# Mixed network of attention, expert layers and a selective scan

A Trainium2 kernel in raw Bass, and a series of changes to it. Each change is traced through the code, then its result is given.

`experts` splits float32 operands into a float32r high part and a remainder, and `three` sums three matmul products into PSUM. Each unit `n`, one (set, 512-token group, lot) triple, passes through four engines: the tensor engine forms gate and up products and, where shares are used, a share product at `k == 0`, ScalarE applies Silu and copies `hid_high`, VectorE multiplies by the share, where used, and by up, Pool subtracts to get `hid_rest`, and `down` accumulates into `out_ps`. `gate_ps`, `acted` and `hidden` have two slots, `hid_high` and `hid_rest` three, and `share_ps` and `up_ps` one each. Counting semaphores such as `gate_ready`, `acted`, `weighted`, `hidden`, `hidden_high`, `hidden_rest` and `down_done` order the engines. A barrier after every turn clears them.

## The inputs

The reference program's inputs, by name, type and shape:

~~~text
L0_attn_a_x: float32 [8, 256, 128]
L0_attn_a_ln1_g: float32 [128]
L0_attn_a_ln1_b: float32 [128]
L0_attn_a_w_qkv: float32 [128, 384]
L0_attn_a_b_qkv: float32 [384]
L0_attn_a_w_out: float32 [128, 128]
L0_attn_a_b_out: float32 [128]
L0_attn_a_ln2_g: float32 [128]
L0_attn_a_ln2_b: float32 [128]
L0_attn_a_w1: float32 [128, 512]
L0_attn_a_b1: float32 [512]
L0_attn_a_w2: float32 [512, 128]
L0_attn_a_b2: float32 [128]
L0_attn_b_rms1_w: float32 [128]
L0_attn_b_rms2_w: float32 [128]
L0_attn_b_in_proj_w: float32 [128, 512]
L0_attn_b_conv_w: float32 [256, 1, 4]
L0_attn_b_conv_b: float32 [256]
L0_attn_b_x_proj_w: float32 [256, 96]
L0_attn_b_dt_proj_w: float32 [64, 256]
L0_attn_b_dt_proj_b: float32 [256]
L0_attn_b_A_log: float32 [256, 16]
L0_attn_b_D_skip: float32 [256]
L0_attn_b_out_proj_w: float32 [256, 128]
L0_attn_b_router_w: float32 [128, 8]
L0_attn_b_Wg: float32 [8, 128, 512]
L0_attn_b_Wu: float32 [8, 128, 512]
L0_attn_b_Wd: float32 [8, 512, 128]
L0_ffn_wqkv: float32 [2, 128, 1536]
L0_ffn_q_scale: float32 [2, 64]
L0_ffn_k_scale: float32 [2, 64]
L0_ffn_wo: float32 [2, 512, 128]
L0_ffn_ln_g: float32 [2, 128]
L0_ffn_ln_b: float32 [2, 128]
L0_ffn_w1: float32 [2, 128, 682]
L0_ffn_b1: float32 [2, 682]
L0_ffn_w2: float32 [2, 341, 128]
L0_ffn_b2: float32 [2, 128]
L1_attn_a_Wq: float32 [128, 128]
L1_attn_a_bq: float32 [128]
L1_attn_a_Wk: float32 [128, 128]
L1_attn_a_bk: float32 [128]
L1_attn_a_Wv: float32 [128, 128]
L1_attn_a_bv: float32 [128]
L1_attn_a_Wo: float32 [128, 128]
L1_attn_a_bo: float32 [128]
L1_attn_b_pos_embed: float32 [4, 256, 128]
L1_attn_b_W_Q: float32 [16, 128, 64]
L1_attn_b_b_Q: float32 [16, 64]
L1_attn_b_W_K: float32 [16, 128, 64]
L1_attn_b_b_K: float32 [16, 64]
L1_attn_b_W_V: float32 [16, 128, 64]
L1_attn_b_b_V: float32 [16, 64]
L1_attn_b_W_O: float32 [16, 64, 128]
L1_attn_b_b_O: float32 [128]
L1_ffn_gate_w: float32 [16, 128]
L1_ffn_gate_bias: float32 [16]
L1_ffn_gate_proj: float32 [16, 176, 128]
L1_ffn_up_proj: float32 [16, 176, 128]
L1_ffn_down_proj: float32 [16, 128, 176]
L1_ffn_shared_gate_w: float32 [352, 128]
L1_ffn_shared_up_w: float32 [352, 128]
L1_ffn_shared_down_w: float32 [128, 352]
~~~

## The kernel

This version passes the check below. Parts that the changes do not touch are left out, as marked.

~~~python
from collections import namedtuple
from contextlib import ExitStack
import numpy as np
import concourse.bass as bass
from concourse import mybir
F32 = mybir.dt.float32
BF16 = mybir.dt.bfloat16
F32R = mybir.dt.float32r
ALU = mybir.AluOpType
ACT = mybir.ActivationFunctionType
AX = mybir.AxisListType.X
P = 128
SEQS, LEN = 8, 256
TOK = SEQS * LEN
GROUP = 512
TILES = TOK // P
EPS = 1e-5
MASKED = -1e30
A_HEADS, A_DIM = 16, 8
F_HEADS, F_DIM = 8, 64
D_HEADS, D_DIM = 16, 64
HID_F, HIDP_F = 341, 384
N_EXP, FFN = 8, 512
E2, I2, SHARED = 16, 176, 352
ROUTED = E2 * I2
LOTS2 = -(-(ROUTED + SHARED) // P)
D_INNER, STATE, DT_RANK = 256, 16, 64
COLS = {
# ... lines 29 to 57 left out
class Net:
    def __init__(self, nc, ctx):
        self.nc, self.ctx, self.sets, self.tensors = nc, ctx, {}, 0
    def sbuf(self, name, shape, dt=F32, ctx=None):
        self.tensors += 1
        return (ctx or self.ctx).enter_context(self.nc.sbuf_tensor(f"{name}_{self.tensors}", shape, dt))
    def psum(self, name, shape, ctx):
        self.tensors += 1
        return ctx.enter_context(self.nc.psum_tensor(f"{name}_{self.tensors}", shape, F32))
    def signals(self, kind, names):
        if kind not in self.sets:
            got = [self.ctx.enter_context(self.nc.semaphore(f"{kind}_{n}")) for n in names]
# ... lines 70 to 90 left out
        def cut(t, c):
            return t[:, c * GROUP:(c + 1) * GROUP]
        with nc.Block(no_gpsimd_drain=True) as block:
            @block.gpsimd
            def _(pool):
                if shift:
                    half = P // 2
                    by_seq = moved[half:P, :].rearrange("p (s t) -> p s t", s=SEQS)
                    src_seq = src[half:P, :].rearrange("p (s t) -> p s t", s=SEQS)
                    pool.tensor_copy(moved[0:half, :], src[0:half, :]).then_inc(s.shifted, 1)
                    pool.memset(by_seq[:, :, 0:1], 0.0).then_inc(s.shifted, 1)
                    pool.tensor_copy(by_seq[:, :, 1:LEN], src_seq[:, :, 0:LEN - 1]).then_inc(s.shifted, 1)
            @block.tensor
            def _(pe):
                if shift:
                    pe.wait_ge(s.shifted, 3)
                if not root_mean_square:
                    for c in range(chunks):
                        pe.matmul(mean_ps[:, c, :], ones, cut(moved, c), start=True, stop=True)\
                          .then_inc(s.mean_ready, 1)
                for c in range(chunks):
                    pe.wait_ge(s.squared, c + 1)
                    pe.matmul(var_ps[:, c, :], ones, cut(squared, c), start=True, stop=True)\
                      .then_inc(s.var_ready, 1)
            @block.scalar
            def _(act):
                order = Order(act, s.act_steps)
                nc.scalar.preload_act_table_set("natural_log_exp_and_others")
                for c in range(chunks):
                    if not root_mean_square:
                        act.wait_ge(s.centred, c + 1)
                    act.activation(cut(squared, c), cut(centred, c), ACT.Square).then_inc(s.squared, 1)
                for c in range(chunks):
                    act.wait_ge(s.var_ready, c + 1)
                    order.step(act.activation(cut(std, c), var_ps[:, c, :], ACT.Ln, bias=net.w("k", "eps")))
                    act.activation(cut(std, c), cut(std, c), ACT.Exp, scale=-0.5).then_inc(s.std_ready, 1)
            @block.vector
            def _(dve):
                if shift:
                    dve.wait_ge(s.shifted, 3)
                if not root_mean_square:
                    for c in range(chunks):
                        dve.wait_ge(s.mean_ready, c + 1)
                        dve.tensor_tensor(cut(centred, c), cut(moved, c), mean_ps[:, c, :], ALU.subtract)\
                           .then_inc(s.centred, 1)
                    dve.wait_ge(s.centred, chunks)
                order = Order(dve, s.steps)
                for c in range(chunks):
                    dve.wait_ge(s.std_ready, c + 1)
                    done = dve.tensor_tensor(cut(dst, c), cut(centred, c), cut(std, c), ALU.mult)
                    if gain is not None:
                        order.step(done)
                        if bias is None:
                            dve.tensor_scalar(cut(dst, c), cut(dst, c), gain, None, ALU.mult)
                        else:
                            dve.tensor_scalar(cut(dst, c), cut(dst, c), gain, bias, ALU.mult, ALU.add)
        nc.all_engine_barrier(sems_to_clear=span(s))
def mlp(net, src, dst, chunks, func, out_bias=None, also=None, shares=None):
# ... lines 149 to 163 left out
    with ExitStack() as ctx:
# ... lines 165 to 174 left out
        n_share = shares.shape[0] if shares is not None else 0
        def down(pe, c):
            pe.wait_ge(s.hidden_ready, c + 1)
            rows = chunks[c]["rows"]
            pe.matmul(out_ps[:, :], chunks[c]["down"], hidden[0:rows, c % 2, :],
                      start=(c == 0), stop=(c == n_chunks - 1)).then_inc(s.down_done, 1)
        with nc.Fori(0, TOK // GROUP) as i:
            with nc.Block(no_gpsimd_drain=True) as block:
                @block.tensor
                def _(pe):
                    pe.wait_ge(s.x_ready, 1)
                    for c, lot in enumerate(chunks):
                        rows, b = lot["rows"], c % 2
                        if c >= 2:
                            pe.wait_ge(s.act_done if gated else s.hidden_ready, c - 1)
                        pe.matmul(gate_ps[0:rows, b, :], lot["gate"], xin[:, :], start=True, stop=True)\
                          .then_inc(s.gate_ready, 1)
                        if gated:
                            if c >= 2:
                                pe.wait_ge(s.hidden_ready, c - 1)
                            k = numbers[c]
                            if k is not None and (c == 0 or numbers[c - 1] != k):
                                if k >= 2:
                                    pe.wait_ge(s.hidden_ready, last_chunk[k - 2] + 1)
                                pe.matmul(share_ps[:, k % 2, :], matrices[k], share_in[0:n_share, :],
                                          start=True, stop=True)
                            pe.matmul(up_ps[0:rows, b, :], lot["up"], xin[:, :], start=True, stop=True)\
                              .then_inc(s.up_ready, 1)
                        if c >= 1:
                            down(pe, c - 1)
                    down(pe, n_chunks - 1)
                @block.scalar
                def _(act):
                    for c, lot in enumerate(chunks):
                        rows, b = lot["rows"], c % 2
                        act.wait_ge(s.gate_ready, c + 1)
                        bias = lot.get("gate_bias")
                        more = {} if bias is None else {"bias": bias}
                        if gated:
                            if c >= 2:
                                act.wait_ge(s.hidden_ready, c - 1)
                            act.activation(acted[0:rows, b, :], gate_ps[0:rows, b, :], func, **more)\
                               .then_inc(s.act_done, 1)
                        else:
                            if c >= 2:
                                act.wait_ge(s.down_done, c - 1)
                            act.activation(hidden[0:rows, b, :], gate_ps[0:rows, b, :], func, **more)\
                               .then_inc(s.hidden_ready, 1)
                @block.vector
                def _(dve):
# ... lines 225 to 228 left out
                    if gated:
                        for c, lot in enumerate(chunks):
                            rows, b = lot["rows"], c % 2
                            dve.wait_ge(s.act_done, c + 1)
                            dve.wait_ge(s.up_ready, c + 1)
                            left = acted[0:rows, b, :]
                            if numbers[c] is not None:
# ... lines 236 to 238 left out
                            if c >= 2:
                                dve.wait_ge(s.down_done, c - 1)
                            out = hidden[0:rows, b, :]
                            if lot.get("up_bias") is not None:
# ... lines 243 to 245 left out
                            else:
                                dve.tensor_tensor(out, left, up_ps[0:rows, b, :], ALU.mult)\
                                   .then_inc(s.hidden_ready, 1)
                    dve.wait_ge(s.down_done, n_chunks)
                    here = dst[:, bass.ds(i * GROUP, GROUP)]
                    if out_bias is not None:
# ... lines 252 to 256 left out
                                                     also[:, bass.ds(i * GROUP, GROUP)], ALU.add))
                    dve.tensor_tensor(here, here, total[:, :], ALU.add)
            nc.all_engine_barrier(sems_to_clear=span(s))
def experts(net, src, dst, group, phases, share_high, share_rest, also=None):
    nc = net.nc
    s = net.signals("exp", [
        "zeroed", "opened", "high_done", "rest_done", "w_high", "w_rest", "gate_ready", "up_ready", "share_ready", "acted",
        "weighted", "hidden", "hidden_high", "hidden_rest", "down_done", "added"])
    groups = TOK // GROUP
    W = 3 * P
    n_exp = share_high.shape[0]
    most = max(lots for _, _, lots, _ in phases)
    with ExitStack() as ctx:
        x_high = net.sbuf("e_xh", [P, TOK], F32R, ctx=ctx)
        x_rest = net.sbuf("e_xr", [P, TOK], F32R, ctx=ctx)
        w_high = net.sbuf("e_wh", [P, 2, most, W], F32R, ctx=ctx)
        w_rest = net.sbuf("e_wr", [P, 2, most, W], F32R, ctx=ctx)
        spread = net.sbuf("e_spread", [n_exp, 2, P], F32R, ctx=ctx)
        acted = net.sbuf("e_acted", [P, 2, GROUP], ctx=ctx)
        hidden = net.sbuf("e_hidden", [P, 2, GROUP], ctx=ctx)
        hid_high = net.sbuf("e_hh", [P, 3, GROUP], F32R, ctx=ctx)
        hid_rest = net.sbuf("e_hr", [P, 3, GROUP], F32R, ctx=ctx)
        zeros = net.sbuf("e_zeros", [P, GROUP], BF16, ctx=ctx)
        gate_ps = net.psum("e_gate", [P, 2, GROUP], ctx)
        up_ps = net.psum("e_up", [P, GROUP], ctx)
        share_ps = net.psum("e_share", [P, GROUP], ctx)
        out_ps = net.psum("e_out", [P, groups, GROUP], ctx)
        def cut(t, g):
            return t[:, g * GROUP:(g + 1) * GROUP]
        def zero_sum(pe, start):
            for g in range(groups):
                last = pe.matmul(out_ps[:, g, :], zeros[:, 0:P], zeros[:, :], start=start, stop=not start)
            return last
        def three(pe, out, w, wr, x, xr, start, stop):
            pe.matmul(out, w, x, start=start, stop=False)
            pe.matmul(out, w, xr, start=False, stop=False)
            return pe.matmul(out, wr, x, start=False, stop=stop)
        with nc.Block(no_gpsimd_drain=True) as block:
            @block.gpsimd
            def _(pool):
                pool.memset(zeros[:, :], 0.0).then_inc(s.zeroed, 1)
            @block.tensor
            def _(pe):
                pe.wait_ge(s.zeroed, 1)
                zero_sum(pe, True)
            @block.scalar
            def _(act):
                for g in range(groups):
                    act.activation(cut(x_high, g), cut(src, g), ACT.Copy).then_inc(s.high_done, 1)
            @block.vector
            def _(dve):
                for g in range(groups):
                    dve.wait_ge(s.high_done, g + 1)
                    dve.tensor_tensor(cut(x_rest, g), cut(src, g), cut(x_high, g).bitcast(F32), ALU.subtract)
        nc.all_engine_barrier(sems_to_clear=span(s))
        first_lot = 0
        for turns, sets, lots, share_of in phases:
            units = [(e, g, k) for e in range(sets) for g in range(groups) for k in range(lots)]
            N = len(units)
            per_set = groups * lots
            def weights_of(i, e, first_lot=first_lot, sets=sets, lots=lots):
                w = net.w(group, "w")[:, (first_lot + e * lots) * W:]
                return w[:, bass.ds(i * (sets * lots * W), lots * W)]
            def turn(i):
                with nc.Block(no_gpsimd_drain=True) as block:
                    @block.tensor
                    def _(pe):
                        def down(n):
                            e, g, k = units[n]
                            pe.wait_ge(s.hidden_rest, n + 1)
                            b, h = e % 2, n % 3
                            three(pe, out_ps[:, g, :], w_high[:, b, k, 2 * P:], w_rest[:, b, k, 2 * P:],
                                  hid_high[:, h, :], hid_rest[:, h, :], False, False).then_inc(s.down_done, 1)
                        for n, (e, g, k) in enumerate(units):
                            b = e % 2
                            if n % per_set == 0:
                                pe.wait_ge(s.w_high, e + 1)
                                pe.wait_ge(s.w_rest, e + 1)
                            if n >= 2:
                                pe.wait_ge(s.acted, n - 1)
                            three(pe, gate_ps[:, n % 2, :], w_high[:, b, k, 0:P], w_rest[:, b, k, 0:P],
                                  cut(x_high, g), cut(x_rest, g), True, True).then_inc(s.gate_ready, 1)
                            if n >= 3:
                                down(n - 3)
                            if share_of is not None and k == 0:
                                if n >= 1:
                                    pe.wait_ge(s.weighted, n)
                                pe.matmul(share_ps[:, :], spread[:, b, :], cut(share_high, g),
                                          start=True, stop=False)
                                pe.matmul(share_ps[:, :], spread[:, b, :], cut(share_rest, g),
                                          start=False, stop=True).then_inc(s.share_ready, 1)
                            if n >= 1:
                                pe.wait_ge(s.hidden, n)
                            three(pe, up_ps[:, :], w_high[:, b, k, P:2 * P], w_rest[:, b, k, P:2 * P],
                                  cut(x_high, g), cut(x_rest, g), True, True).then_inc(s.up_ready, 1)
                        for n in range(max(0, N - 3), N):
                            down(n)
                    @block.scalar
                    def _(act):
                        def take_weights(e):
                            if e >= 2:
                                act.wait_ge(s.down_done, (e - 1) * per_set)
                            if share_of is not None:
                                act.activation(spread[:, e % 2, :], share_of(i, e), ACT.Copy)
                            act.activation(w_high[:, e % 2, 0:lots, :].rearrange("p k w -> p (k w)"),
                                           weights_of(i, e), ACT.Copy).then_inc(s.w_high, 1)
                        def high(n):
                            act.wait_ge(s.hidden, n + 1)
                            if n >= 3:
                                act.wait_ge(s.down_done, n - 2)
                            act.activation(hid_high[:, n % 3, :], hidden[:, n % 2, :], ACT.Copy)\
                               .then_inc(s.hidden_high, 1)
                        take_weights(0)
                        for n, (e, g, k) in enumerate(units):
                            act.wait_ge(s.gate_ready, n + 1)
                            if n >= 2:
                                act.wait_ge(s.hidden, n - 1)
                            act.activation(acted[:, n % 2, :], gate_ps[:, n % 2, :], ACT.Silu)\
                               .then_inc(s.acted, 1)
                            if n >= 1:
                                high(n - 1)
                            if n % per_set == 2 and e + 1 < sets:
                                take_weights(e + 1)
                        high(N - 1)
                    @block.gpsimd
                    def _(pool):
                        def rest_weights(e):
                            pool.wait_ge(s.w_high, e + 1)
                            pool.tensor_tensor(w_rest[:, e % 2, 0:lots, :].rearrange("p k w -> p (k w)"),
                                               weights_of(i, e),
                                               w_high[:, e % 2, 0:lots, :].rearrange("p k w -> p (k w)").bitcast(F32),
                                               ALU.subtract).then_inc(s.w_rest, 1)
                        rest_weights(0)
                        for n, (e, g, k) in enumerate(units):
                            pool.wait_ge(s.hidden_high, n + 1)
                            pool.tensor_tensor(hid_rest[:, n % 3, :], hidden[:, n % 2, :],
                                               hid_high[:, n % 3, :].bitcast(F32), ALU.subtract)\
                                .then_inc(s.hidden_rest, 1)
                            if n % per_set == 1 and e + 1 < sets:
                                rest_weights(e + 1)
                    @block.vector
                    def _(dve):
                        for n, (e, g, k) in enumerate(units):
                            dve.wait_ge(s.acted, n + 1)
                            if share_of is not None:
                                dve.wait_ge(s.share_ready, n // lots + 1)
                                dve.tensor_tensor(acted[:, n % 2, :], acted[:, n % 2, :], share_ps[:, :], ALU.mult)\
                                   .then_inc(s.weighted, 1)
                                dve.wait_ge(s.weighted, n + 1)
                            dve.wait_ge(s.up_ready, n + 1)
                            if n >= 2:
                                dve.wait_ge(s.hidden_rest, n - 1)
                            dve.tensor_tensor(hidden[:, n % 2, :], acted[:, n % 2, :], up_ps[:, :], ALU.mult)\
                               .then_inc(s.hidden, 1)
                nc.all_engine_barrier(sems_to_clear=span(s))
            if turns > 1:
# ... lines 413 to 417 left out
        with nc.Block(no_gpsimd_drain=True) as block:
            @block.tensor
            def _(pe):
                zero_sum(pe, False).then_inc(s.opened, 1)
            @block.gpsimd
            def _(pool):
                if also is not None:
                    for g in range(groups):
                        pool.tensor_tensor(cut(dst, g), cut(dst, g), cut(also, g), ALU.add).then_inc(s.added, 1)
            @block.vector
            def _(dve):
                dve.wait_ge(s.opened, 1)
                for g in range(groups):
                    if also is not None:
                        dve.wait_ge(s.added, g + 1)
                    dve.tensor_tensor(cut(dst, g), cut(dst, g), out_ps[:, g, :], ALU.add)
        nc.all_engine_barrier(sems_to_clear=span(s))
def gate(net, src, high, rest, experts):
    nc = net.nc
    E, T = experts, TILES
    s = net.signals("gate", ["logits_ready", "scored", "steps", "chosen", "turned", "copied", "act_steps"])
    weights = net.w("m", "router") if E == N_EXP else net.w("g", "gate")
    with ExitStack() as ctx:
# ... lines 441 to 465 left out
        with nc.Block(no_gpsimd_drain=True) as block:
            @block.tensor
            def _(pe):
                for t in range(T):
                    last = pe.matmul(logits[:, t, :], src[:, t * P:(t + 1) * P], weights, start=True, stop=True)
                last.then_inc(s.logits_ready, 1)
                pe.wait_ge(s.chosen, 1)
                for t in range(T):
                    last = pe.transpose(turned[:, t * P:(t + 1) * P], x[:, t, :], net.w("k", "ident"))
                last.then_inc(s.turned, 1)
            @block.scalar
            def _(act):
                if E == N_EXP:
                    act.wait_ge(s.steps, 2)
                    act.activation(y[:, :, :], x[:, :, :], ACT.Exp).then_inc(s.scored, 1)
                else:
                    act.wait_ge(s.logits_ready, 1)
                    act.activation(y[:, :, :], logits[:, :, :], ACT.Sigmoid).then_inc(s.scored, 1)
                act.wait_ge(s.turned, 1)
                act.activation(high[:, :], turned[:, :], ACT.Copy).then_inc(s.copied, 1)
            @block.vector
            def _(dve):
# ... lines 488 to 530 left out
def attention(net, kind, src, dst, mask, scale, wq, wk, wv, wo, bq=None, bk=None, bv=None, bo=None,
              q_gain=None, k_gain=None):
    nc = net.nc
    small = kind in ("bucket", "window")
    rotary = kind == "local"
    heads = {"bucket": A_HEADS, "window": A_HEADS, "local": F_HEADS, "causal": D_HEADS}[kind]
    dim = A_DIM if small else D_DIM
    width = heads * dim
    parts = width // P
    seqs = 2
    pairs = heads // 2
    units = seqs * pairs
    all_heads = 2 * units
    lag = 2 if rotary else 1
    lot = P // dim
    lots = all_heads // lot
# ... lines 547 to 576 left out
                uses["out", closes(lot_at(h, 2))] = len(uses) + 1
            if j == 0 and rotary and 1 <= t <= units:
                uses["squares", t - 1] = len(uses) + 1
    with ExitStack() as ctx:
        xs = net.sbuf("t_x", [P, seqs, LEN], ctx=ctx)
        qk = net.sbuf("t_qk", [P, 3, 2, LEN], ctx=ctx)
        v_sb = net.sbuf("t_v", [P, seqs, 2, width], ctx=ctx)
        k_one = net.sbuf("t_kone", [P, 3, 2, LEN], ctx=ctx) if small else None
        probs = net.sbuf("t_probs", [P, 3, 384], ctx=ctx)
        turned = net.sbuf("t_turned", [P, 3, 384], ctx=ctx)
        neg_max = net.sbuf("t_negmax", [P, all_heads, 2], ctx=ctx)
        sums = net.sbuf("t_sums", [P, all_heads, 2], ctx=ctx)
        zero_key = net.sbuf("t_zero", [P, all_heads], ctx=ctx)
        o_sb = net.sbuf("t_o", [P, 2, 2, P], ctx=ctx)
        o_t = net.sbuf("t_ot", [P, seqs, parts, LEN], ctx=ctx)
        if rotary:
            raw = net.sbuf("t_raw", [P, 2, 2 * LEN], ctx=ctx)
            sq = net.sbuf("t_sq", [P, 2, 2 * LEN], ctx=ctx)
            cosd = net.sbuf("t_cos", [P, 2, 2 * LEN], ctx=ctx)
            sind = net.sbuf("t_sin", [P, 2, 2 * LEN], ctx=ctx)
            size = sq
# ... lines 598 to 601 left out
        op = net.psum("t_op", [P, 2, 512], ctx)
        ident = net.w("k", "ident")
        def head_q(h, tile):
            u, j = h // 2, h % 2
            cut = slice(tile * P, (tile + 1) * P)
            if small:
                return qk[:, u // pairs, 0, cut]
            return qk[64 * j:64 * j + 64, u % 3, 0, cut]
        def head_k(h, tiles):
            u, j = h // 2, h % 2
            cut = slice(tiles[0] * P, (tiles[-1] + 1) * P)
            if small:
                return k_one[:, u % 3, j, cut]
            return qk[64 * j:64 * j + 64, u % 3, 1, cut]
        with nc.Fori(0, SEQS // seqs) as i:
            with nc.Block(no_gpsimd_drain=True) as block:
                @block.tensor
                def _(pe):
# ... lines 620 to 622 left out
                    def project(u):
                        r, c = u // pairs, 0 if small else u % pairs
                        if projected(u) > 1:
                            pe.wait_ge(s.raw_ready if rotary else s.proj_read if small else s.qk_done,
                                       projected(u) - 1)
                        for n, wt in enumerate((wq, wk)):
                            last = pe.matmul(proj_ps[:, n, :], wt[:, c * P:(c + 1) * P], xs[:, r, :],
                                             start=True, stop=True)
                        last.then_inc(s.proj_ready, 1)
                    def project_v(u):
                        r, n = u // pairs, v_piece(u)
# ... lines 634 to 637 left out
                    def scores(h):
# ... lines 639 to 645 left out
                        for q, ks, at in segs:
                            last = pe.matmul(sc[:, h % 2, at:at + P * len(ks)], head_q(h, q), head_k(h, ks),
                                             start=False, stop=(q == 1))
                        last.then_inc(s.scores_ready, 1)
                    def turn(h):
                        pe.wait_ge(s.probs_ready, h + 1)
                        if h >= 2:
                            pe.wait_ge(s.turned_read, h - 1)
                        for n in range(3):
                            last = pe.transpose(tp[:, h % 2, n * P:(n + 1) * P],
                                                probs[:, h % 3, n * P:(n + 1) * P], ident)
                        last.then_inc(s.turned, 1)
                    def mix(h):
                        r, hr, g, j = h // heads, h % heads, h // lot, h % lot
                        pe.wait_ge(s.turned_read, h + 1)
                        piece = 2 * (hr * dim // v_w) + 1
                        pe.wait_ge(s.side_read, uses["v", r * pairs + piece])
                        if j == 0 and g >= 2:
                            pe.wait_ge(s.out_copied, g - 1)
                        for q, ks, at0 in segs:
                            for n, k in enumerate(ks):
                                at = at0 + P * n
                                last = pe.matmul(op[:, g % 2, q * P + j * dim:q * P + (j + 1) * dim],
                                                 turned[:, h % 3, at:at + P],
                                                 v_sb[:, r, k, hr * dim:(hr + 1) * dim],
                                                 start=(n == 0), stop=(n == len(ks) - 1))
                        last.then_inc(s.mixed, 1)
                    def turn_out(g):
                        pe.wait_ge(s.out_scaled, g + 1)
                        for q in range(2):
                            last = pe.transpose(op[:, g % 2, 256 + q * P:256 + (q + 1) * P], o_sb[:, g % 2, q, :],
                                                ident)
                        last.then_inc(s.out_turned, 1)
                    def project_out(r):
                        pe.wait_ge(s.out_copied, (r + 1) * lots // seqs)
                        side(("out", r))
                        for c in range(parts):
                            last = pe.matmul(side_ps[:, 0:LEN], wo[:, c * P:(c + 1) * P], o_t[:, r, c, :],
                                             start=(c == 0), stop=(c == parts - 1))
                        last.then_inc(s.side_ready, 1)
                    pe.wait_ge(s.x_ready, 1)
                    for t in range(turns):
                        if t < units:
                            if projects(t):
# ... lines 690 to 715 left out
                def _(act):
                    order = Order(act, s.act_steps)
                    nc.scalar.preload_act_table_set("natural_log_exp_and_others")
                    for t in range(turns):
# ... lines 720 to 731 left out
                        for j, h in enumerate((2 * (t - lag), 2 * (t - lag) + 1)):
                            if 0 <= h < all_heads:
# ... lines 734 to 736 left out
                                for n, (q, ks, at) in enumerate(segs):
                                    w = P * len(ks)
                                    last = act.activation(probs[:, h % 3, at:at + w], sc[:, h % 2, at:at + w],
                                                          ACT.Exp, bias=neg_max[:, h, n:n + 1],
                                                          accum_out=sums[:, h, n:n + 1])
                                last.then_inc(s.probs_ready, 1)
                                if kind == "bucket" and h % lot == lot - 1:
                                    act.activation(zero_key[:, h + 1 - lot:h + 1], neg_max[:, h + 1 - lot:h + 1, 0],
# ... lines 745 to 753 left out
                def _(pool):
                    if rotary:
                        for t in range(units + 1):
                            if t < units:
                                pool.wait_ge(s.raw_ready, t + 1)
                                if t >= 2:
                                    pool.wait_ge(s.sum_ready, t - 1)
                                pool.tensor_tensor(cosd[:, t % 2, :], raw[:, t % 2, :],
                                                   net.w("k", "qcos", 0, 2 * LEN), ALU.mult).then_inc(s.cos_ready, 1)
                            if t >= 1:
                                u = t - 1
                                pool.wait_ge(s.side_read, uses["rot", u])
                                pool.wait_ge(s.cos_ready, u + 1)
                                pool.tensor_tensor(sind[:, u % 2, :], sind[:, u % 2, :], cosd[:, u % 2, :], ALU.add)\
                                    .then_inc(s.sum_ready, 1)
                    if small:
                        for u in range(units):
                            shape = [P, 2, LEN]
                            c = u % pairs
                            pool.wait_ge(s.proj_read, projected(u))
                            if u >= 3:
                                pool.wait_ge(s.scores_ready, 2 * (u - 3) + 2)
                            pool.tensor_tensor(k_one[:, u % 3, :, :],
                                               qk[:, u // pairs, 1, :].unsqueeze(1).to_broadcast(shape),
                                               net.w("k", "heads8", 2 * c, 2 * c + 2).unsqueeze(2)
                                               .to_broadcast(shape), ALU.mult).then_inc(s.k_spread, 1)
                @block.vector
                def _(dve):
                    order = Order(dve, s.vec_steps)
                    def read_projection(u):
                        c = 0 if small else u % pairs
                        slot = u // pairs if small else u % 3
                        dve.wait_ge(s.proj_ready, projected(u))
                        if not small and u >= 3:
                            dve.wait_ge(s.scores_ready, 2 * (u - 3) + 2)
                        dve.tensor_scalar(qk[:, slot, 0, :], proj_ps[:, 0, :], bq[:, c:c + 1], scale,
                                          ALU.add, ALU.mult)
                        dve.tensor_scalar(qk[:, slot, 1, :], proj_ps[:, 1, :], bk[:, c:c + 1], None, ALU.add)\
                           .then_inc(s.proj_read if small else s.qk_done, 1)
                    def read_v(u):
                        r, n = u // pairs, v_piece(u)
                        cut = slice((n // 2) * v_w, (n // 2 + 1) * v_w)
                        dve.wait_ge(s.side_ready, uses["v", u])
                        out = v_sb[:, r, n % 2, cut]
                        if bv is None:
                            dve.tensor_copy(out, side_ps[:, 0:v_w]).then_inc(s.side_read, 1)
                        else:
                            dve.tensor_tensor(out, side_ps[:, 0:v_w], bv[:, cut], ALU.add)\
                               .then_inc(s.side_read, 1)
                    def maxima(h):
                        dve.wait_ge(s.scores_ready, h + 1)
                        (q0, k0, a0), (q1, k1, a1) = segs
                        first = dve.tensor_reduce(neg_max[:, h, 0:1], sc[:, h % 2, a0:a0 + P * len(k0)], AX, ALU.max,
# ... lines 807 to 813 left out
                    def copy_turned(h):
                        dve.wait_ge(s.turned, h + 1)
                        if h >= 3:
                            dve.wait_ge(s.mixed, h - 2)
                        dve.tensor_copy(turned[:, h % 3, :], tp[:, h % 2, 0:384]).then_inc(s.turned_read, 1)
                    def scale_out(g):
                        mine = sums[:, g * lot:(g + 1) * lot, :]
                        dve.wait_ge(s.mixed, (g + 1) * lot)
                        if kind == "bucket":
                            dve.wait_ge(s.extra_ready, g + 1)
# ... lines 824 to 836 left out
                            done = dve.tensor_tensor(o_sb[:, g % 2, :, :], o_sb[:, g % 2, :, :],
                                                     net.w("k", "seen").unsqueeze(2).to_broadcast([P, 2, P]), ALU.mult)
                        done.then_inc(s.out_scaled, 1)
                    def copy_out(g):
                        dve.wait_ge(s.out_turned, g + 1)
                        r, c = g // (lots // seqs), g % (lots // seqs)
                        dve.tensor_copy(o_t[:, r, c, :], op[:, g % 2, 2 * P:4 * P]).then_inc(s.out_copied, 1)
                    def add_out(r):
                        dve.wait_ge(s.side_ready, uses["out", r])
                        to = dst[:, r * LEN:][:, bass.ds(i * (seqs * LEN), LEN)]
                        if bo is None:
                            dve.tensor_tensor(to, to, side_ps[:, 0:LEN], ALU.add).then_inc(s.side_read, 1)
                        else:
                            dve.scalar_tensor_tensor(out=to, in0=side_ps[:, 0:LEN], scalar=bo, in1=to,
# ... lines 851 to 857 left out
                    else:
                        dve.tensor_copy(flat, src[:, bass.ds(at, seqs * LEN)]).then_inc(s.x_ready, 1)
                    for t in range(turns):
                        if rotary and 0 <= t - 2 < units:
# ... lines 862 to 864 left out
                            if u >= 3:
                                dve.wait_ge(s.scores_ready, 2 * (u - 3) + 2)
                            dve.tensor_tensor(qk[:, u % 3, :, :].rearrange("p a t -> p (a t)"), sind[:, u % 2, :],
                                              size[:, u % 2, :], ALU.mult).then_inc(s.qk_done, 1)
# ... lines 869 to 895 left out
def selective_scan(net, src, dst):
# ... lines 897 to 901 left out
    C, R = D_INNER // P, 2
    T = R * LEN
    with ExitStack() as ctx:
# ... lines 905 to 931 left out
            def _(act):
                act.activation(rates[:, :], net.w("m", "alog"), ACT.Exp).then_inc(s.rates_ready, 1)
            @block.vector
            def _(dve):
                dve.wait_ge(s.rates_ready, 1)
                dve.tensor_scalar(rates[:, :], rates[:, :], -1.0, None, ALU.mult)
                dve.memset(decay[:, :, :, :, 0:1].rearrange("p b c r o -> p (b c r) o"), 0.0)
                dve.tensor_copy(spread[:, :], net.w("k", "ident", rows=STATE))
        nc.all_engine_barrier(sems_to_clear=span(s))
        with nc.Fori(0, SEQS // R) as i:
            with nc.Block(no_gpsimd_drain=True) as block:
                @block.tensor
                def _(pe):
# ... lines 945 to 951 left out
                    for out, a, b in ((low_ps[0:DT_RANK, :], 0, DT_RANK),
                                      (rows_ps[0:STATE, 2, :], DT_RANK, DT_RANK + STATE),
                                      (rows_ps[0:STATE, 3, :], DT_RANK + STATE, DT_RANK + 2 * STATE)):
                        for c in range(C):
                            last = pe.matmul(out, wx[:, c, a:b], xi[:, c, :], start=(c == 0), stop=(c == C - 1))
                        last.then_inc(s.low_ready, 1)
                    pe.wait_ge(s.low_copied, 1)
                    for c in range(C):
# ... lines 960 to 990 left out
                def _(act):
                    for c in range(C):
                        act.wait_ge(s.in_ready, C + c + 1)
                        act.activation(z[:, c, :], rows_ps[:, c, :], ACT.Silu).then_inc(s.z_done, 1)
                    for c in range(C):
                        act.wait_ge(s.conv_done, c + 1)
                        act.activation(xi[:, c, :], conv[:, c, :], ACT.Silu, bias=net.w("m", "cb", c, c + 1))\
                           .then_inc(s.x_acted, 1)
                    nc.scalar.preload_act_table_set("natural_log_exp_and_others")
                    for m in range(2):
                        act.wait_ge(s.low_ready, 2 + m)
                        act.activation(high[:, m, :], rows_ps[0:STATE, 2 + m, :], ACT.Copy)\
                           .then_inc(s.high_ready, 1)
                    order = Order(act, s.dt_steps)
                    act.wait_ge(s.dt_biased, C)
                    order.step(act.activation(soft, pre[:, :, :], ACT.Abs))
                    order.step(act.activation(soft, soft, ACT.Exp, scale=-1.0))
                    order.step(act.activation(soft, soft, ACT.Ln, bias=net.w("k", "one")))
                    act.wait_ge(s.delta_ready, 1)
                    for n in range(STATE):
                        if n >= 2:
                            act.wait_ge(s.scanned, n - 1)
                        for c in range(C):
                            last = act.activation(decay[:, n % 2, c, :, 1:LEN], by_seq(delta, c)[:, :, 1:LEN],
                                                  ACT.Exp, scale=rates[:, c * STATE + n:c * STATE + n + 1])
                        last.then_inc(s.decay_ready, 1)
                        act.wait_ge(s.rows_ready, n + 1)
                        if n >= 2:
                            act.wait_ge(s.hc_ready, n - 1)
                        act.activation(c_sb[:, n % 2, :], rows_ps[:, 2 * (n % 2) + 1, :], ACT.Copy)\
                           .then_inc(s.c_copied, 1)
                @block.gpsimd
                def _(pool):
                    for n in range(STATE):
                        b = n % 2
                        pool.wait_ge(s.scanned, n + 1)
                        pool.wait_ge(s.c_copied, n + 1)
                        if n >= 2:
                            pool.wait_ge(s.summed, n - 1)
                        pool.tensor_tensor(hc[:, b, :, :], state[:, b, :, :],
                                           c_sb[:, b, :].unsqueeze(1).to_broadcast([P, C, T]), ALU.mult)\
                            .then_inc(s.hc_ready, 1)
                    for c in range(C):
                        pool.wait_ge(s.skipped, c + 1)
                        pool.tensor_tensor(y[:, c, :], y[:, c, :], z[:, c, :], ALU.mult).then_inc(s.gated, 1)
# ... lines 1036 to 1101 left out
def model(nc, x_in, blobs, out, stages):
    with ExitStack() as ctx:
        net = Net(nc, ctx)
        X = net.sbuf("X", [P, TOK])
        H = net.sbuf("H", [P, TOK])
        G = net.sbuf("G", [P, TOK])
# ... lines 1108 to 1113 left out
        loaded = ctx.enter_context(nc.semaphore("loaded"))
        experts_loaded = ctx.enter_context(nc.semaphore("experts_loaded"))
        stored = ctx.enter_context(nc.semaphore("stored"))
# ... lines 1117 to 1124 left out
                def _(sp):
                    for g in ["q"] + early:
                        load(sp, g, loaded)
                    sp.dma_start(X[:, :], x_in).then_inc(loaded, 16)
                    for g in late:
                        load(sp, g, experts_loaded)
                    load(sp, "e" if "M" in stages else "h", experts_loaded)
                    sp.wait_ge(loaded, 16 * (2 + len(early)))
                @block.vector
                def _(dve):
                    dve.wait_ge(loaded, 16 * (2 + len(early)))
                    dve.tensor_copy(net.ident16[:, :], net.w("k", "ident"))
                    for m, t in masks.items():
                        dve.tensor_copy(t[:, :], net.w("q", m))
# ... lines 1139 to 1141 left out
                def _(sp):
                    sp.wait_ge(experts_loaded, n)
# ... lines 1144 to 1220 left out
                    def _(sp):
                        load(sp, "h", experts_loaded)
# ... lines 1223 to 1228 left out
            def _(sp):
                sp.dma_start(out, X[:, :]).then_inc(stored, 16)
                sp.wait_ge(stored, 16)
# ... lines 1232 to 1249 left out
def _constants():
# ... lines 1251 to 1266 left out
    def table(a):
        return np.ascontiguousarray(np.tile(np.concatenate([a, a], 1), (1, 2)).T.astype(f))
# ... lines 1269 to 1281 left out
    def before(n):
        return np.tile((np.arange(n)[None, :] < np.arange(n)[:, None]).astype(f).reshape(1, -1), (P, 1))
# ... lines 1284 to 1342 left out
STAGES = "AFMFCHDH"
def kernel(**inputs):
# ... lines 1345 to 1348 left out
    dram = {n: nc.dram_tensor(n, a.shape, F32, kind="ExternalInput").ap() for n, a in arrays.items()}
    out = nc.dram_tensor("out_dram", (P, TOK), F32, kind="ExternalOutput").ap()
# ... lines 1351 to 1354 left out
~~~

## The check

Each version is built for the chip and then run in the instruction-level simulator with its race detector on. The run must end, and the outputs must be finite and agree with the reference within bounds. A version can fail by a data race (a PSUM bank conflict among them), a semaphore race, a deadlock, NaN or inf, wrong values, a read of memory that it has not written, or a refusal by the build. The simulator fills memory that was never written with NaN and refuses most reads of bytes that still belong to an earlier tile.

## Change 1, to the kernel above

~~~diff
--- before.py
+++ after.py
@@ -260,7 +260,7 @@
 def experts(net, src, dst, group, phases, share_high, share_rest, also=None):
     nc = net.nc
     s = net.signals("exp", [
-        "zeroed", "opened", "high_done", "rest_done", "w_high", "w_rest", "gate_ready", "up_ready", "share_ready", "acted",
+        "zeroed", "opened", "high_done", "rest_done", "w_high", "w_rest", "gate_ready", "up_ready", "acted",
         "weighted", "hidden", "hidden_high", "hidden_rest", "down_done", "added"])
     groups = TOK // GROUP
     W = 3 * P
@@ -274,8 +274,8 @@
         spread = net.sbuf("e_spread", [n_exp, 2, P], F32R, ctx=ctx)
         acted = net.sbuf("e_acted", [P, 2, GROUP], ctx=ctx)
         hidden = net.sbuf("e_hidden", [P, 2, GROUP], ctx=ctx)
-        hid_high = net.sbuf("e_hh", [P, 3, GROUP], F32R, ctx=ctx)
-        hid_rest = net.sbuf("e_hr", [P, 3, GROUP], F32R, ctx=ctx)
+        hid_high = net.sbuf("e_hh", [P, 2, GROUP], F32R, ctx=ctx)
+        hid_rest = net.sbuf("e_hr", [P, 2, GROUP], F32R, ctx=ctx)
         zeros = net.sbuf("e_zeros", [P, GROUP], BF16, ctx=ctx)
         gate_ps = net.psum("e_gate", [P, 2, GROUP], ctx)
         up_ps = net.psum("e_up", [P, GROUP], ctx)
@@ -324,7 +324,7 @@
                         def down(n):
                             e, g, k = units[n]
                             pe.wait_ge(s.hidden_rest, n + 1)
-                            b, h = e % 2, n % 3
+                            b, h = e % 2, n % 2
                             three(pe, out_ps[:, g, :], w_high[:, b, k, 2 * P:], w_rest[:, b, k, 2 * P:],
                                   hid_high[:, h, :], hid_rest[:, h, :], False, False).then_inc(s.down_done, 1)
                         for n, (e, g, k) in enumerate(units):
@@ -332,25 +332,25 @@
                             if n % per_set == 0:
                                 pe.wait_ge(s.w_high, e + 1)
                                 pe.wait_ge(s.w_rest, e + 1)
-                            if n >= 2:
-                                pe.wait_ge(s.acted, n - 1)
-                            three(pe, gate_ps[:, n % 2, :], w_high[:, b, k, 0:P], w_rest[:, b, k, 0:P],
-                                  cut(x_high, g), cut(x_rest, g), True, True).then_inc(s.gate_ready, 1)
-                            if n >= 3:
-                                down(n - 3)
                             if share_of is not None and k == 0:
                                 if n >= 1:
                                     pe.wait_ge(s.weighted, n)
                                 pe.matmul(share_ps[:, :], spread[:, b, :], cut(share_high, g),
                                           start=True, stop=False)
                                 pe.matmul(share_ps[:, :], spread[:, b, :], cut(share_rest, g),
-                                          start=False, stop=True).then_inc(s.share_ready, 1)
+                                          start=False, stop=True)
+                            if n >= 2:
+                                pe.wait_ge(s.acted, n - 1)
+                            three(pe, gate_ps[:, n % 2, :], w_high[:, b, k, 0:P], w_rest[:, b, k, 0:P],
+                                  cut(x_high, g), cut(x_rest, g), True, True).then_inc(s.gate_ready, 1)
+                            if n >= 2:
+                                down(n - 2)
                             if n >= 1:
                                 pe.wait_ge(s.hidden, n)
                             three(pe, up_ps[:, :], w_high[:, b, k, P:2 * P], w_rest[:, b, k, P:2 * P],
                                   cut(x_high, g), cut(x_rest, g), True, True).then_inc(s.up_ready, 1)
-                        for n in range(max(0, N - 3), N):
-                            down(n)
+                        down(N - 2)
+                        down(N - 1)
                     @block.scalar
                     def _(act):
                         def take_weights(e):
@@ -362,9 +362,9 @@
                                            weights_of(i, e), ACT.Copy).then_inc(s.w_high, 1)
                         def high(n):
                             act.wait_ge(s.hidden, n + 1)
-                            if n >= 3:
-                                act.wait_ge(s.down_done, n - 2)
-                            act.activation(hid_high[:, n % 3, :], hidden[:, n % 2, :], ACT.Copy)\
+                            if n >= 2:
+                                act.wait_ge(s.down_done, n - 1)
+                            act.activation(hid_high[:, n % 2, :], hidden[:, n % 2, :], ACT.Copy)\
                                .then_inc(s.hidden_high, 1)
                         take_weights(0)
                         for n, (e, g, k) in enumerate(units):
@@ -389,8 +389,8 @@
                         rest_weights(0)
                         for n, (e, g, k) in enumerate(units):
                             pool.wait_ge(s.hidden_high, n + 1)
-                            pool.tensor_tensor(hid_rest[:, n % 3, :], hidden[:, n % 2, :],
-                                               hid_high[:, n % 3, :].bitcast(F32), ALU.subtract)\
+                            pool.tensor_tensor(hid_rest[:, n % 2, :], hidden[:, n % 2, :],
+                                               hid_high[:, n % 2, :].bitcast(F32), ALU.subtract)\
                                 .then_inc(s.hidden_rest, 1)
                             if n % per_set == 1 and e + 1 < sets:
                                 rest_weights(e + 1)
@@ -399,7 +399,6 @@
                         for n, (e, g, k) in enumerate(units):
                             dve.wait_ge(s.acted, n + 1)
                             if share_of is not None:
-                                dve.wait_ge(s.share_ready, n // lots + 1)
                                 dve.tensor_tensor(acted[:, n % 2, :], acted[:, n % 2, :], share_ps[:, :], ALU.mult)\
                                    .then_inc(s.weighted, 1)
                                 dve.wait_ge(s.weighted, n + 1)
~~~

The change cuts `hid_high` and `hid_rest` to two slots, runs `down` two units behind, and moves the share matmuls ahead of the gate matmuls, dropping `share_ready`. Two things are to be checked: whether the wait on `acted` places the vector engine's read of `share_ps` after both share matmuls, and whether the `down_done` wait in `high` frees each of the two slots without a circular wait.

For a unit `n` with `k == 0` the tensor queue holds the two share matmuls, then the three gate matmuls, the last of which increments `gate_ready`. Silu of unit `n` waits for `gate_ready` at `n + 1`, and the vector engine waits for that Silu through `acted` at `n + 1`. The Trainium skill's page "PSUM — Partial Sum Buffer" states that matmuls start and complete in program order, so the count covers both share matmuls. Units with `k > 0` read a result issued earlier still. The next share matmuls wait for `weighted` at `n`, hence for every earlier reader.

From unit 2, `high(n)` waits for `down_done` at `n - 1`, so `down(n - 2)`, the last reader of slot `n % 2`, has finished. Pool writes `hid_rest` only after that `high`. `down(n - 2)` stands in tensor turn `n` before the up matmuls and needs `hidden_rest` at `n - 1`, which rests on `high(n - 2)`, never on `high(n)`. The loop covers units 0 to `N - 3`, and the closing calls cover `N - 2` and `N - 1`. Every awaited count is reached.

Verdict: it passes the check.

Result: the version passed the check.

## Change 2, to the kernel above

~~~diff
--- before.py
+++ after.py
@@ -349,8 +349,8 @@
                                 pe.wait_ge(s.hidden, n)
                             three(pe, up_ps[:, :], w_high[:, b, k, P:2 * P], w_rest[:, b, k, P:2 * P],
                                   cut(x_high, g), cut(x_rest, g), True, True).then_inc(s.up_ready, 1)
-                        for n in range(max(0, N - 3), N):
-                            down(n)
+                        down(N - 2)
+                        down(N - 1)
                     @block.scalar
                     def _(act):
                         def take_weights(e):
~~~

The change replaces the closing loop over the last three units by the two calls `down(N - 2)` and `down(N - 1)`. Two things are to be checked: whether the main loop and the closing calls together run `down` exactly once for every unit from 0 to `N - 1`, and whether every `down_done` count that `high` and `take_weights` wait for is reached.

The main loop still calls `down(n - 3)` under `if n >= 3:`, so turns 3 to `N - 1` run `down` for units 0 to `N - 4`. The closing calls run units `N - 2` and `N - 1`. Unit `N - 3` is in neither. `groups` is 2048 / 512 = 4, so `N` is at least 4 and `N - 3` is always a real unit. `down` runs `N - 1` times for `N` units.

The largest count that `high` awaits is `N - 3`, in `high(N - 1)`, and the main loop supplies exactly that many. `take_weights(sets - 1)` asks for `(sets - 2) * per_set`, which is smaller. The barrier with `sems_to_clear=span(s)` resets the counters after every turn, so the missing increment stops nothing.

The turn therefore ends normally. Unit `N - 3` has its `hid_high` and `hid_rest` computed, but its three matmuls into `out_ps[:, g, :]` are never issued, and `zero_sum` adds only zeros. Each turn loses one lot's product for 512 tokens, and the final add carries wrong values into `dst`.

Verdict: it gives wrong values.

Result: the version gave wrong values.

~~~text
output 0 (8, 256, 128): relative error 7.117e-02 (under 2e-2 is asked for); farthest at (4, 226, 56): 19.439983367919922 for -45.52763748168945
~~~

## Change 3, to the kernel above

~~~diff
--- before.py
+++ after.py
@@ -389,8 +389,8 @@
                         rest_weights(0)
                         for n, (e, g, k) in enumerate(units):
                             pool.wait_ge(s.hidden_high, n + 1)
-                            pool.tensor_tensor(hid_rest[:, n % 3, :], hidden[:, n % 2, :],
-                                               hid_high[:, n % 3, :].bitcast(F32), ALU.subtract)\
+                            pool.tensor_tensor(hid_rest[:, n % 2, :], hidden[:, n % 2, :],
+                                               hid_high[:, n % 2, :].bitcast(F32), ALU.subtract)\
                                 .then_inc(s.hidden_rest, 1)
                             if n % per_set == 1 and e + 1 < sets:
                                 rest_weights(e + 1)
~~~

The change makes the Pool subtraction index `hid_rest` and `hid_high` by `n % 2`, while the buffers keep three slots and their other users keep `n % 3`. Two things are to be checked: whether the `hid_high` slot that Pool subtracts is the one `high(n)` filled for that unit, and whether the `hid_rest` slot that `down(n)` reads is the one Pool wrote for it.

`high` fills `hid_high` slots 0, 1, 2 for units 0, 1, 2. Pool now uses slots 0, 1, 0 for the same units. For unit 2 it subtracts slot 0, unit 0's copy, from `hidden[:, 0, :]`, which holds unit 2. The operand belongs to another unit.

The same subtraction writes `hid_rest` slot 0, which `down(0)` reads in the second matmul of `three`. Pool's only wait there is `hidden_high` at 3, supplied by `high(2)`. The guard `if n >= 3:` gives `high(2)` no `down_done` wait. ScalarE reaches `high(2)` after Silu of unit 3, which waits for `gate_ready` at 4. On the tensor queue the gate matmuls of unit 3 are followed directly by `down(0)`. Pool's write is thus ordered after that gate and after nothing later, so it is unordered against `down(0)`'s read of `hid_rest` slot 0: a data race.

`down(2)` also reads `hid_rest` slot 2, which no line now writes. It waits for `hidden_rest` at 3, given by this very Pool write, so the race is met first.

Verdict: it fails with a data race.

Result: the version failed with a data race.

~~~text
RaceCondition: Single-core race (core 0)
WRITE(e_hr_185) without proper synchronization with prior op READ(e_hr_185) which is PE instruction #3511, but this WRITE is only synchronized with PE instructions through #3509.
Prior Instruction I-4841 :  PE Matmult out=[dt.float32@e_out_190_set:[[2048, 128], [1, 512]]] in=[dt.float32r@e_hr_185_set:[[1536, 128], [1, 512]], dt.float32r@e_wh_179_set+256:[[1536, 128], [1, 128]]] start_tensor_calc=False stop_tensor_calc=False tile_size=(128, 128) tile_position=(0, 0) 
Current Instruction I-5501 :  PL TensorTensor wait:S[exp_hidden_high]>=3 out=[dt.float32r@e_hr_185_set:[[1536, 128], [1, 512]]] in=[dt.float32@e_hidden_183_set:[[1024, 128], [1, 512]], dt.float32@e_hh_184_set:[[1536, 128], [1, 512]]] op=AluOpType.subtract  update:S[exp_hidden_rest]++1
~~~

## Change 4, to the kernel above

~~~diff
--- before.py
+++ after.py
@@ -399,7 +399,6 @@
                         for n, (e, g, k) in enumerate(units):
                             dve.wait_ge(s.acted, n + 1)
                             if share_of is not None:
-                                dve.wait_ge(s.share_ready, n // lots + 1)
                                 dve.tensor_tensor(acted[:, n % 2, :], acted[:, n % 2, :], share_ps[:, :], ALU.mult)\
                                    .then_inc(s.weighted, 1)
                                 dve.wait_ge(s.weighted, n + 1)
~~~

The change removes the vector engine's wait on `share_ready` before it multiplies `acted` by `share_ps`; the tensor engine's order and increments stay. Two things are to be checked: whether the remaining wait on `acted` places that read after both share matmuls of the same unit, and whether the tensor engine's wait on `weighted` keeps `share_ps` from being rewritten before its last reader has finished.

In turn 0 the tensor queue issues three gate matmuls, the last incrementing `gate_ready`, and then the two share matmuls into `share_ps`. Silu of unit 0 waits for `gate_ready` at 1 and raises `acted` to 1. The vector engine waits for `acted` at 1 and then multiplies by `share_ps[:, :]`. This chain covers the first three matmuls. The share matmuls are the fourth and fifth, and their `share_ready` increment is awaited by nobody.

`pe.wait_ge(s.weighted, n)` stands before the share matmuls of unit `n`, and `weighted` counts the multiplications that read `share_ps`. A rewrite therefore follows every earlier reader, and this place holds. It orders writes after reads, not the read after its own write.

So for a unit with `k == 0` the vector read of `share_ps` and the tensor writes to it are unordered in one bank on all partitions. The Trainium skill's page "PSUM — Partial Sum Buffer" says that such an overlap raises a collision error and corrupts the read. The read can also precede the shares altogether.

Verdict: it fails with a data race.

Result: the version failed with a data race.

~~~text
PsumBankConflict: PSUM bank conflict (core 0): DVE READ(e_share_189) and the earlier PE WRITE(e_share_189) both use PSUM bank 3, partitions 0-31, and nothing orders them: the earlier instruction is PE instruction #3489 and engine DVE is only synchronized with PE instructions through #3487. Two engines may not access one 2048-byte PSUM bank within the same 32-partition quadrant at the same time, reads included and whether or not their bytes overlap (here partitions 0-127 on PE and 0-127 on DVE): the bank is one single-ported RAM per partition and the hardware does not arbitrate. On trn2 the NEFF runs to completion and NRT reports TRAINIUM_NC_ERROR_TYPE_PSUM_COLLISION (NRT_EXEC_COMPLETED_WITH_ERR, code 1004), a colliding read can return corrupted data and a colliding Activation or DVE write is mostly dropped; measured for every pairing of a PE write, an Activation read or write and a DVE read or write in one block, clean across quadrants and across banks. Order the two with a semaphore wait, or put them on different banks. (neuron-cc's scheduler fences such pairs, in a pass concourse does not run; Tile serializes the accesses to each PSUM bank.)
[cut]
~~~
